# A change to a kernel

A Trainium2 kernel in Tile. Each change is traced through the code before it is run; then its result is given, and at the end why.

## The inputs

From the reference program:

~~~python
kernel_name = 'mk_adj_resnorm_d2_adj_128_db3c4a'
def setup_inputs(seed: int = 0):
    np.random.seed(seed)
    _w = jnp.asarray
    def _rec_inputs():
        import jax
        import jax.numpy as jnp
        _gk = jax.random.key(seed)
        x = -0.003407 + 1.001 * jax.random.normal(jax.random.fold_in(_gk, 1), (2708, 128), jnp.float32)
        _a = jax.random.bernoulli(jax.random.fold_in(_gk, 2), 0.0014771, (2708, 2708))
        _a = jnp.logical_or(_a, jnp.swapaxes(_a, -1, -2))
        _a = jnp.logical_or(_a, jnp.eye(2708, dtype=bool))
        _af = _a.astype(jnp.float32)
        _af = _af * jax.random.uniform(jax.random.fold_in(_gk, 3), (2708, 2708), jnp.float32, 0.05, 5.06092)
        adj = _af
        return x, adj
    x, adj = _rec_inputs()
    def _L0_gnn_setup():
        import jax, jax.numpy as jnp
        import numpy as np
        N = 1024
        D = 128
        H = 8
        key = jax.random.key(seed)
        ks = jax.random.split(key, 7)
        s = (D * H) ** (-0.5)
        return {'x': jax.random.normal(ks[0], (N, D), dtype=jnp.float32), 'spatial_encoding': jax.random.normal(ks[1], (N, N), dtype=jnp.float32), 'edge_encoding': jax.random.normal(ks[2], (N, N), dtype=jnp.float32), 'Wq': jax.random.normal(ks[3], (D * H, D), dtype=jnp.float32) * s, 'Wk': jax.random.normal(ks[4], (D * H, D), dtype=jnp.float32) * s, 'Wv': jax.random.normal(ks[5], (D * H, D), dtype=jnp.float32) * s, 'Wo': jax.random.normal(ks[6], (D, D * H), dtype=jnp.float32) * s}
    _L0_gnn_all = _L0_gnn_setup()
    _L0_gnn_in = {k: v for k, v in _L0_gnn_all.items() if k in ('Wq', 'Wk', 'Wv', 'Wo', )}
    del _L0_gnn_all
    def _L1_gnn_setup():
        import jax, jax.numpy as jnp
        import numpy as np
        N = 16384
        DIM_IN = 128
        DIM_OUT = 128
        HIDDEN = (DIM_IN + DIM_OUT) // 2
        def gcn(x, adj, W, b):
            return adj @ (x @ W) + b
        key = jax.random.key(seed)
        ks = jax.random.split(key, 8)
        s_in = 1.0 / np.sqrt(DIM_IN)
        s_h = 1.0 / np.sqrt(HIDDEN)
        return {'x': jax.random.normal(ks[0], (N, DIM_IN), dtype=jnp.float32), 'adj': jax.random.uniform(ks[1], (N, N), dtype=jnp.float32) * (1.0 / N), 'W2': jax.random.uniform(ks[2], (DIM_IN, HIDDEN), minval=-s_in, maxval=s_in, dtype=jnp.float32), 'b2': jnp.zeros((HIDDEN,), dtype=jnp.float32), 'W4': jax.random.uniform(ks[3], (HIDDEN, DIM_OUT), minval=-s_h, maxval=s_h, dtype=jnp.float32), 'b4': jnp.zeros((DIM_OUT,), dtype=jnp.float32), 'res_w': jax.random.uniform(ks[4], (DIM_OUT, HIDDEN), minval=-s_h, maxval=s_h, dtype=jnp.float32), 'res_b': jax.random.uniform(ks[5], (DIM_OUT,), minval=-s_h, maxval=s_h, dtype=jnp.float32)}
    _L1_gnn_all = _L1_gnn_setup()
    _L1_gnn_in = {k: v for k, v in _L1_gnn_all.items() if k in ('W2', 'b2', 'W4', 'b4', 'res_w', 'res_b', )}
    del _L1_gnn_all
    return {
        "x": x,
        "adj": adj,
        "L0_gnn_Wq": _L0_gnn_in["Wq"],
        "L0_gnn_Wk": _L0_gnn_in["Wk"],
        "L0_gnn_Wv": _L0_gnn_in["Wv"],
        "L0_gnn_Wo": _L0_gnn_in["Wo"],
        "L1_gnn_W2": _L1_gnn_in["W2"],
        "L1_gnn_b2": _L1_gnn_in["b2"],
        "L1_gnn_W4": _L1_gnn_in["W4"],
        "L1_gnn_b4": _L1_gnn_in["b4"],
        "L1_gnn_res_w": _L1_gnn_in["res_w"],
        "L1_gnn_res_b": _L1_gnn_in["res_b"],
    }
~~~

## The kernel

This version passes the check below. Parts that the changes do not touch are left out, as marked.

~~~python
from contextlib import ExitStack
import concourse.bass as bass
import concourse.tile as tile
from concourse import mybir
from concourse.bass import ds, ts
from concourse.masks import make_identity
from concourse._compat import with_exitstack
F32 = mybir.dt.float32
F32R = mybir.dt.float32r
I32 = mybir.dt.int32
AF = mybir.ActivationFunctionType
ALU = mybir.AluOpType
AX = mybir.AxisListType
PSUM = bass.MemoryType.PSUM
DRAM = bass.MemoryType.DRAM
P = 128
H = 8
GB = 4
NB = 512
QB = 452
VW = H + 1
SUM_LOW = 1e-6
SUM_HIGH = 1e30
NEAR_LOW = 1e-30
NEAR_HIGH = 1e18
EPS = 1e-5
def chunks(n, w):
    return [(i, min(w, n - i)) for i in range(0, n, w)]
def interleave(plan, blocks, short, amid=(), bufs=4, patience=0.1):
    SCORES, SAME_ROWS, AFTER_SHORT, SHOWN, PRODUCT, SHORT_PRODUCT, AGAIN, ADD, OVERLAP, COPY, MULTIPLY, HOP = (
        0.40, 0.2, 0.31, 0.15, 0.89, 0.96, 0.80, 1.04, 0.03, 0.56, 3.1, 0.12)
    EXP, EXP_ADDED, EXP_TILE = 0.07, 0.14, 0.37
    PROJECT, TAKE, SPLIT = 0.5, 0.36, 1.0
# ... lines 34 to 90 left out
        wide = any(m == short for m, _ in tiles)
# ... lines 92 to 110 left out
def ends_of(plan, short):
    last = {}
    for i, (pieces, two, _) in enumerate(plan):
        for m in [m for p in pieces for m, _ in p] + [two]:
            last[m] = i
    order = sorted(last, key=lambda m: (last[m], m != short, m))
    return order[0], order[-1]
@with_exitstack
def graph_attention_gcn(ctx: ExitStack, tc: tile.TileContext, x, xT, adj, adjT, adjP,
                        WqT, WkT, WvT, WoT, W2, b2, W4, b4, res_wT, res_b, out):
    nc = tc.nc
    N, D = x.shape
    R = N * D
    NG = D // GB
    MC = chunks(N, P)
    NM = len(MC)
    NBS = chunks(N, NB)
    QBS = chunks(N, QB)
    NU = NM - 1
    SHORT = MC[NU][1]
    assert SHORT <= 32
    TWO_EXP = (2, 3, 5, 8, 10, 12, 14, 17, 20)
    half_scale = 0.5 * D ** -0.5
    const = ctx.enter_context(tc.tile_pool(name="const", bufs=1))
    dram = ctx.enter_context(tc.tile_pool(name="dram", bufs=1, space=DRAM))
    ident = const.tile([P, P], F32, name="ident")
    make_identity(nc, ident)
    qs = dram.tile([4 * H, R], F32, name="qs")
    ks = dram.tile([2 * H, R], F32, name="ks")
    vs = dram.tile([R, H], F32, name="vs")
    os_ = dram.tile([H + 1, R], F32, name="os")
    near_exp = {(b, m): dram.tile([P, QB], F32, name=f"ne{b}_{m}") for b in range(len(QBS)) for m in TWO_EXP}
    ends = const.tile([P, 2, len(QBS) * len(TWO_EXP)], F32, name="ends")
    wo = const.tile([P, H, D], F32, name="wo")
    w2, w4 = (const.tile([P, P], F32, name=f"w{i}") for i in range(2))
    near0 = const.tile([P, N], F32, name="near0")
    ot0 = const.tile([P, H + 1, P], F32, name="ot0")
    x0 = const.tile([P, D], F32, name="x0")
    b2_sb, b4_sb, rb_sb, bias = (const.tile([P, 1], F32, name=f"b{i}") for i in range(4))
# ... lines 150 to 155 left out
    with ExitStack() as s:
        kept = s.enter_context(tc.tile_pool(name="kept", bufs=1))
        raw = s.enter_context(tc.tile_pool(name="raw", bufs=1))
        kpool = s.enter_context(tc.tile_pool(name="kpool", bufs=2))
        qpool = s.enter_context(tc.tile_pool(name="qpool", bufs=2))
        cols = s.enter_context(tc.tile_pool(name="cols", bufs=9))
        twos = s.enter_context(tc.tile_pool(name="twos", bufs=3))
        ecols = s.enter_context(tc.tile_pool(name="ecols", bufs=7))
        k_short = [kept.tile([P, P], F32R, name=f"k_short{i}") for i in range(2)]
        v_short = [kept.tile([P, P], F32, name=f"v_short{i}") for i in range(2)]
        vals = [kept.tile([P, NU, GB * VW], F32, name=f"vals{i}") for i in range(2)]
        v_first = [kept.tile([P, P], F32, name=f"v_first{i}") for i in range(2)]
# ... lines 168 to 192 left out
        def chunks_of(tiles):
            (m, _), (m1, _) = tiles
            return m if m == m1 else (m, m1)
# ... lines 196 to 202 left out
        groups, raw_keys, values, queries, adj_cols, exp_cols, acc = {}, {}, {}, {}, {}, {}, {}
        def load_keys(g, h, queue=nc.sync):
            if h == 0:
                groups[g] = kpool.tile([P, NU, P], F32R, tag="k", name="k"), k_short[g % 2], vals[g % 2], v_short[g % 2]
                raw_keys[g] = raw.tile([P, N], F32R, tag="k_raw", name="k_raw")
            queue.dma_start(raw_keys[g][ds(2 * H * h, 2 * H), :].bitcast(F32), ks[:, ds((GB * g + h // 2) * N, N)])
        def order_keys(g, i, copy=nc.gpsimd.tensor_copy):
            t, (k, kz, _, _) = raw_keys[g], groups[g]
            if i < 8:
                n = P // 8
                copy(k[:, :, ts(i, n)], t[:, ts(i, n * NU)].rearrange("p (q c) -> p c q", c=NU))
            else:
                for j in range(GB):
                    r = ds(32 * j, 32)
                    copy(kz[r, ds(32 * j, SHORT)], t[r, ds(P * NU, SHORT)])
        def load_values(g, j):
            if j == 0:
                values[g] = raw.tile([P, GB, NU * H], F32, tag="v_raw", name="v_raw")
            vz = v_short[g % 2]
            r0 = (GB * g + j) * N
            nc.sync.dma_start(values[g][:, j, :], vs[ds(r0, P * NU), :].rearrange("(p c) e -> p (c e)", c=NU))
            nc.sync.dma_start(vz[ds(32 * j, SHORT), ds(32 * j, H)], vs[ds(r0 + P * NU, SHORT), :])
        def spread_values(g, j):
            to = vals[g % 2].rearrange("p c (j e) -> p j c e", e=VW)
            v = values[g][:, j, :].rearrange("p (c e) -> p c e", e=H)
            nc.gpsimd.tensor_copy(to[:, j, :, :H], v)
            nc.gpsimd.tensor_copy(v_first[g % 2][:, ds(32 * j, H)], v[:, first_chunk, :])
        def load_q(g, b, j, queue=nc.sync):
            n0, nw = QBS[b]
            if j == 0:
                queries[g, b] = qpool.tile([P, QB], F32R, tag="q", name="q")
            queue.dma_start(queries[g, b][ds(32 * j, 32), :nw].bitcast(F32), qs[:, ds((GB * g + j) * N + n0, nw)])
        chunk_rows = adjP.rearrange("(c p) n -> p c n", p=P)
        def load_adj(n, queue=nc.sync):
            g, b, m = loads[n]
            n0, nw = QBS[b]
            if isinstance(m, tuple):
                t = adj_cols[g, b, m] = twos.tile([P, 2, QB], F32, tag="two", name="two")
                x, x1 = ((i + 1) % NM for i in m)
                queue.dma_start(t[:, :, :nw], chunk_rows[:, ds(x, 2, step=x1 - x), ds(n0, nw)])
            elif m < 0 and g > 0:
                t = exp_cols[g, b, -1 - m] = ecols.tile([P, QB], F32, tag="ecol", name="ecol")
                queue.dma_start(t[:, :nw], near_exp[b, -1 - m][:, :nw])
            else:
                t = adj_cols[g, b, m] = cols.tile([P, QB], F32, tag="col", name="col")
# ... lines 248 to 250 left out
        epool = s.enter_context(tc.tile_pool(name="weights", bufs=5))
        ppool = s.enter_context(tc.tile_pool(name="products", bufs=4))
        opool = s.enter_context(tc.tile_pool(name="sums", bufs=2))
        proj = s.enter_context(tc.tile_pool(name="proj", bufs=1))
        ps = s.enter_context(tc.tile_pool(name="ps_s", bufs=2, space=PSUM))
        pq = s.enter_context(tc.tile_pool(name="ps_q", bufs=1, space=PSUM))
        pa = s.enter_context(tc.tile_pool(name="ps_a", bufs=1, space=PSUM))
        s.enter_context(tc.manual_schedule())
        projections = (WkT, ks), (WqT, qs), (WvT, vs)
        FIRST = 2
        assert GB * N <= P * P
        quarters = [(c, i, h) for c in range(FIRST, NM) for i in range(3) for h in range(4)]
        QW = 2 * P
        given = {}
        def flat(t, n=1):
            t = t.rearrange("p a b -> p (a b)")
            return t if n == 1 else t.rearrange("p (n w) -> p n w", n=n)
        def load_quarter(n):
            c, i, h = quarters[n]
            i0, mi = MC[c]
            if i == h == 0:
                given[c] = proj.tile([P, P], F32, tag="xc", name="xc")
                nc.sync.dma_start(given[c][:, :mi], xT[:, ds(i0, mi)])
            given[c, i, h] = proj.tile([P, QW], F32, tag="wc", name="wc")
            nc.sync.dma_start(given[c, i, h], projections[i][0][:, ts(h, QW)])
        def project(n):
# ... lines 277 to 279 left out
            pp = ps.tile([P, 2, NB], F32, tag="s", name="s")
            nc.tensor.matmul(pp[:mi, 0, :QW], given[c][:, :mi], given.pop((c, i, h)), start=True, stop=True)
            a = proj.tile([P, QW], F32, tag="pa", name="pa")[:mi]
            nc.vector.tensor_scalar_mul(a, pp[:mi, 0, :QW], half_scale if i == 1 else 1.0)
            def load():
                if n + 1 < len(quarters):
                    load_quarter(n + 1)
# ... lines 287 to 289 left out
            o = proj.tile([P, 2, QW], F32R, tag="pr", name="pr")[:mi]
            def split():
                nc.gpsimd.tensor_copy(o[:, 0], a)
                nc.gpsimd.tensor_sub(o[:, 1], a, o[:, 0].bitcast(F32))
            def store(l, at):
                nc.sync.dma_start(dst.rearrange("r (i g) -> i r g", g=P)[ds(i0, mi), ds(H * at + 2 * h, 2)],
                                  o[:, l].bitcast(F32).rearrange("p (e g) -> p e g", g=P))
            def stores(l):
                for at in (2 * l, 2 * l + 1) if i == 1 else (l,):
                    store(l, at)
            return [split, load, lambda: stores(0), lambda: stores(1)]
        first_w = flat(epool.tile([P, 8, QB], F32, tag="e", name="e"))
        first_x = flat(ppool.tile([P, 3, QB], F32, tag="w", name="w"))
# ... lines 303 to 307 left out
        warm = ps.tile([P, 2, NB], F32, tag="s", name="s")
        for _ in range(8):
            nc.tensor.matmul(warm[:, 0, :P], ident, ident, start=True, stop=True)
        def project_all(c, i, o):
            f = half_scale if i == 1 else 1.0
            for h in range(2):
                pp = ps.tile([P, 2, NB], F32, tag="s", name="s")[:, 0]
                nc.tensor.matmul(pp, first_x[:, ts(c, P)], first_w[:, ts(2 * i + h, NB)], start=True, stop=True)
                r = ts(h, NB)
                if i == 2:
                    nc.scalar.copy(o[:, r], pp)
                    continue
                hi, lo = (o[:, ds(2 * NB * l + NB * h, NB)] for l in range(2))
                nc.scalar.mul(hi.bitcast(F32R), pp, f)
                nc.vector.scalar_tensor_tensor(lo.bitcast(F32R), pp, f, hi, ALU.mult, ALU.subtract)
        def put(o, c, i, rows, part=0, queue=nc.sync):
            r0, n = rows
            dst, r = projections[i][1], ds(c * P + r0, n)
            if i == 2:
                queue.dma_start(dst.rearrange("(i g) e -> i (g e)", g=P)[r], o[ds(r0, n), : 2 * NB])
                return
            l = part // 2 if i == 1 else part
            queue.dma_start(dst.rearrange("r (i g) -> i r g", g=P)[r, ts(part, H)],
                            o[ds(r0, n), ts(l, 2 * NB)].rearrange("p (e g) -> p e g", g=P))
# ... lines 332 to 334 left out
        k0, q0 = (flat(epool.tile([P, 8, QB], F32, tag="e", name="e")) for _ in range(2))
        v0 = flat(ppool.tile([P, 3, QB], F32, tag="w", name="w"))
# ... lines 337 to 360 left out
        q1 = flat(epool.tile([P, 8, QB], F32, tag="e", name="e"))
# ... lines 362 to 365 left out
        jobs += [lambda: put(v1, 1, 2, whole)]
        def order_first(c, copy):
            copy(groups[0][0][:, ds(c, 3), :], raw_keys[0][:, : P * NU].rearrange("p (q c) -> p c q", c=NU)[:, ds(c, 3), :])
        assert NU == 21
        for c, copy in ((0, nc.vector.tensor_copy), (3, nc.scalar.copy), (6, nc.gpsimd.tensor_copy), (9, nc.vector.tensor_copy),
                        (12, nc.scalar.copy), (15, nc.gpsimd.tensor_copy), (18, nc.gpsimd.tensor_copy)):
# ... lines 372 to 375 left out
        def first_exp(b, m):
            nw = QBS[b][1]
            t = ecols.tile([P, QB], F32, tag="ecol", name="ecol")
            x = b * len(TWO_EXP) + TWO_EXP.index(m)
            nc.scalar.activation(t[:, :nw], adj_cols[0, b, -1 - m][:, :nw], AF.Exp, scale=2.0,
                                 accum_out=ends[:, 1, x : x + 1])
            nc.sync.dma_start(near_exp[b, m][:, :nw], t[:, :nw])
            exp_cols[0, b, m] = t
        def look_at_near(g, b, m):
            x = TWO_EXP.index(m)
            if (len(TWO_EXP) - 1 - x) // 2 == g - NG + 5:
                nc.vector.tensor_reduce(ends[:, 0, ds(b * len(TWO_EXP) + x, 1)], exp_cols[g, b, m][:, : QBS[b][1]],
                                        AX.X, ALU.min)
        def score(to, g, b, m, j):
            nw = QBS[b][1]
            k, kz, _, _ = groups[g]
            q = queries[g, b][:, :nw]
            if m == NU:
                nc.tensor.matmul(to[:, :nw], kz, q, start=True, stop=True)
            else:
                r = ds(32 * j, 32)
                nc.tensor.matmul(to[:, :nw], k[r, m, :], q[r], start=True, stop=True)
        def add_near(e, st, g, b, tiles, at):
            nw = QBS[b][1]
            m = chunks_of(tiles)
            a = adj_cols[g, b, m]
            a = a[:, :, :nw] if isinstance(m, tuple) else a[:, :nw].unsqueeze(1).to_broadcast([P, 2, nw])
            nc.vector.tensor_add(e[:, ds(at, 2), :nw], st[:, :, :nw], a)
        def add_up(g, b, m, tiles):
            nw = QBS[b][1]
            _, _, v, vz = groups[g]
            if m == first_chunk:
                acc[g, b] = pa.tile([P, NB], F32, tag="acc", name="acc")
            a = acc[g, b]
            if m == NU:
                e, t = tiles[0]
                nc.tensor.matmul(a[:, :nw], vz, e[:, t, :nw], start=False, stop=False)
                return
            for j in range(GB):
                e, t = tiles[j]
                if m == first_chunk:
                    nc.tensor.matmul(a[ds(32 * j, 32), :nw], v_first[g % 2][:, ds(32 * j, 32)], e[:, t, :nw],
                                     start=True, stop=False)
                else:
                    nc.tensor.matmul(a[ds(32 * j, VW), :nw], v[:, m, ds(VW * j, VW)], e[:, t, :nw],
                                     start=False, stop=(m == last_chunk))
        def hand_on(g, b):
            n0, nw = QBS[b]
            o = opool.tile([P, QB], F32, tag="o", name="o")
            nc.vector.tensor_copy(o[:, :nw], acc.pop((g, b))[:, :nw])
            last = (g, b) == (NG - 1, len(QBS) - 1)
            def store(j):
                (nc.gpsimd if last else nc.sync).dma_start(os_[:, ds((GB * g + j) * N + n0, nw)], o[ds(32 * j, H + 1), :nw])
            stores = [lambda j=j: store(j) for j in range(GB)]
            while last and stores:
                stores.pop(0)()
            return stores
        where = {}
        assert len(plan) == 9
# ... lines 435 to 440 left out
        for what, n, c, beside in interleave(plan, len(steps) // len(plan), NU, amid, bufs=5):
# ... lines 442 to 459 left out
            if c == 0:
                nq = (g, b + 1) if b + 1 < len(QBS) else (g + 1, 0)
                if 3 <= i < 3 + GB and nq[0] < NG:
                    load_q(*nq, i - 3)
# ... lines 464 to 473 left out
                if g == NG - 1 and i % 2 and early:
                    nc.sync.dma_start(*early.pop(0))
                last = max(loads.index((g, b, x), max(0, loaded - 40)) for x in [chunks_of(p) for p in pieces] + [-1 - two])
                while loaded < min(len(loads), last + 1 + ahead):
                    load_adj(loaded)
                    loaded += 1
                e = epool.tile([P, 8, QB], F32, tag="e", name="e")
                sp = pq.tile([P, 3, NB], F32, tag="p", name="p")
                w = ppool.tile([P, 3, QB], F32, tag="w", name="w")
# ... lines 483 to 485 left out
            st = ps.tile([P, 2, NB], F32, tag="s", name="s")
            for r, (m, j) in enumerate(pieces[c]):
                score(st[:, r], g, b, m, j)
                where.setdefault((g, b, m), {})[j] = e, at + r
# ... lines 490 to 495 left out
            if c == len(pieces) - 1:
                look_at_near(g, b, two)
                if n == len(steps) - 1:
                    quotient = opool.tile([P, QB], F32, tag="o", name="o")[:, :P]
                    nc.vector.reciprocal(quotient, ot0[:, H, :])
                    nc.vector.tensor_mul(ot0[:, :H, :], ot0[:, :H, :], quotient.unsqueeze(1).to_broadcast([P, H, P]))
                nc.scalar.activation(w[:, :, :nw], sp[:, :, :nw], AF.Exp, scale=2.0)
                nc.gpsimd.tensor_mul(w[:, :, :nw], w[:, :, :nw],
                                     exp_cols[g, b, two][:, :nw].unsqueeze(1).to_broadcast([P, 3, nw]))
                nc.scalar.activation(e[:, :at, :nw], e[:, :at, :nw], AF.Exp, scale=2.0)
    keep = ctx.enter_context(tc.tile_pool(name="keep1", bufs=1))
    stat = ctx.enter_context(tc.tile_pool(name="stat", bufs=4))
    rw = keep.tile([P, P], F32, name="rw")
    eps = keep.tile([P, 1], F32, name="eps")
    n_fine = keep.tile([1, 1], I32, name="n_fine")
    def statistics(mv, y, w):
        st = stat.tile([P, nc.vector.BN_STATS_DIM], F32, tag="st", name="st")
        nc.vector.bn_stats(st[:w], y)
        nc.vector.bn_aggr(mv, st[:w])
    def layernorm(to, y, w):
        mv = stat.tile([P, nc.vector.BN_AGGR_DIM], F32, tag="mv", name="mv")
        statistics(mv[:w], y, w)
        sd = stat.tile([P, 1], F32, tag="sd", name="sd")
        nc.scalar.activation(sd[:w], mv[:w, 1:2], AF.Sqrt, bias=eps[:w])
        rs = stat.tile([P, 1], F32, tag="rs", name="rs")
        nc.vector.reciprocal(rs[:w], sd[:w])
        nc.vector.tensor_scalar(to, y, mv[:w, 0:1], rs[:w], ALU.subtract, ALU.mult)
    def finish(s):
        NR = 6
        one = s.enter_context(tc.tile_pool(name="one", bufs=1))
        two = s.enter_context(tc.tile_pool(name="two", bufs=2))
        sb = s.enter_context(tc.tile_pool(name="end", bufs=3))
        rpool = s.enter_context(tc.tile_pool(name="rows", bufs=NR))
        cols = s.enter_context(tc.tile_pool(name="near", bufs=20))
        turned = s.enter_context(tc.tile_pool(name="turned", bufs=1, space=PSUM))
        mixed = s.enter_context(tc.tile_pool(name="mixed", bufs=1, space=PSUM))
        wide = s.enter_context(tc.tile_pool(name="wide", bufs=1, space=PSUM))
        s.enter_context(tc.manual_schedule())
        x1 = one.tile([P, NM, D], F32, name="x1")
        hw = one.tile([P, NM, D], F32, name="hw")
        lhT = one.tile([P, N], F32, name="lhT")
        reach = one.tile([P, 2, NM], F32, name="reach")
        mvs = one.tile([P, NM, nc.vector.BN_AGGR_DIM], F32, name="mvs")
        for t, v in ((eps, EPS), (reach, 1.0), (mvs, 1.0)):
            nc.gpsimd.memset(t, v)
        nc.gpsimd.memset(x1[:, NM - 1, :], 0.0)
        given, rows, turns, made, near = {0: (ot0, x0)}, {0: near0}, {}, {}, {}
        accs = [wide.tile([P, NB], F32, tag=f"acc{k}", name="acc1") for k in range(len(NBS))]
        def load(c):
            i0, w = MC[c]
            ot = sb.tile([P, H + 1, P], F32, tag="ot", name="ot")
            nc.sync.dma_start(ot[:w], o3[ds(i0, w)])
            xt = sb.tile([P, D], F32, tag="xt", name="xt", bufs=4)
            nc.sync.dma_start(xt[:w], x[ds(i0, w), :])
            given[c] = ot, xt
        def load_rows(m):
            m0, mw = MC[m]
            rows[m] = rpool.tile([P, N], F32, tag="rows", name="rows")
            nc.sync.dma_start(rows[m][:mw], adjT[ds(m0, mw), :])
        def divide(c):
            w, ot = MC[c][1], given[c][0] if c else ot0
            if c:
                rd = two.tile([P, P], F32, tag="rd", name="rd")
                nc.vector.reciprocal(rd[:w], ot[:w, H, :])
                nc.vector.tensor_mul(ot[:w, :H, :], ot[:w, :H, :], rd[:w].unsqueeze(1).to_broadcast([w, H, P]))
            for i, op in enumerate((ALU.min, ALU.max)):
                nc.vector.tensor_reduce(reach[:w, i, c : c + 1], ot[:w, H, :], AX.X, op)
        def turn(c, h):
            w, ot = MC[c][1], given[c][0]
            pt = turned.tile([P, 4, P], F32, tag="pt", name="pt")
            for e in range(4):
                nc.tensor.transpose(pt[:, e, :w], ot[:w, 4 * h + e, :], ident[:w, :w])
            turns[c, h] = two.tile([P, 4, P], F32, tag=f"oT{h}", name="oT")
            nc.scalar.copy(turns[c, h][:, :, :w], pt[:, :, :w])
        def mix(c):
            w = MC[c][1]
            made[c] = mixed.tile([P, NB], F32, tag="py", name="py")
            for e in range(H):
                nc.tensor.matmul(made[c][:w, :D], turns[c, e // 4][:, e % 4, :w], wo[:, e, :], start=(e == 0), stop=(e == H - 1))
        def add_x(c):
            w = MC[c][1]
            y = two.tile([P, D], F32, tag="y", name="y")
            nc.vector.tensor_add(y[:w], made.pop(c)[:w, :D], given.pop(c)[1][:w])
            statistics(mvs[:w, c, :], y[:w], w)
            sd = stat.tile([P, 1], F32, tag="sd", name="sd")
            nc.scalar.activation(sd[:w], mvs[:w, c, 1:2], AF.Sqrt, bias=eps[:w])
            rs = stat.tile([P, 1], F32, tag="rs", name="rs")
            nc.vector.reciprocal(rs[:w], sd[:w])
            nc.vector.tensor_scalar(x1[:w, c, :], y[:w], mvs[:w, c, 0:1], rs[:w], ALU.subtract, ALU.mult)
        def spread(m, ks):
            mw = MC[m][1]
            for k in ks:
                n0, nw = NBS[k]
                nc.tensor.matmul(accs[k][:, :nw], x1[:mw, m, :], rows[m][:mw, ds(n0, nw)], start=(m == 0), stop=(m == NM - 1))
        NK = len(NBS)
        resident = {0, *range(NM - NR, NM)}
        wanted = [(k, m) for k in range(NK) for m in range(NM) if m not in resident]
        def fetch(n=1):
            for k, m in wanted[:n]:
                (n0, nw), (m0, mw) = NBS[k], MC[m]
                near[k, m] = cols.tile([P, NB], F32, tag="near", name="near")
                nc.sync.dma_start(near[k, m][:mw, :nw], adjT[ds(m0, mw), ds(n0, nw)])
            del wanted[:n]
        for c in (1, 2):
# ... lines 600 to 602 left out
        for c in range(NM):
            if c + 3 < NM:
                load(c + 3)
            while nrow < NM and nrow <= min(c + 4, max(c + NR - 2, NR)):
                load_rows(nrow)
                nrow += 1
            if c == 5:
                nc.sync.dma_start(rw, res_wT)
            if c == 1:
                spread(0, range(NK))
            turn(c, 0)
            if c > 2:
                spread(c - 2, range(3))
            turn(c, 1)
            if c > 2:
                spread(c - 2, range(3, NK))
# ... lines 619 to 623 left out
            if c == 0:
                divide(0)
            else:
                add_x(c)
        assert nrow == NM
        fetch(20)
        nc.vector.tensor_add(bias, b4_sb, rb_sb)
        spread(NM - 2, range(NK))
        block_chunks = [range(n0 // P, -(-(n0 + nw) // P)) for n0, nw in NBS]
        summed = {}
        def take(k):
            nw = NBS[k][1]
            summed[k] = two.tile([P, NB], F32, tag="summed", name="summed")
            (nc.vector.tensor_copy if k % 2 else nc.scalar.copy)(summed[k][:, :nw], accs[k][:, :nw])
        def hidden(k):
            n0, nw = NBS[k]
            pl = turned.tile([P, NB], F32, tag="pt", name="pl")
            nc.tensor.matmul(pl[:, :nw], w2, summed.pop(k)[:, :nw], start=True, stop=True)
            nc.vector.tensor_scalar(lhT[:, ds(n0, nw)], pl[:, :nw], b2_sb, None, ALU.add)
        def hidden_values(k):
            cs = block_chunks[k]
            ph = mixed.tile([P, 4, P], F32, tag="py", name="ph")
            for c in cs:
                m0, mw = MC[c]
                nc.tensor.matmul(ph[:mw, c - cs[0], :], lhT[:, ds(m0, mw)], w4, start=True, stop=True)
            full = len([c for c in cs if MC[c][1] == P])
            nc.scalar.copy(hw[:, ds(cs[0], full), :], ph[:, :full, :])
            for c in cs[full:]:
                nc.vector.tensor_copy(hw[: MC[c][1], c, :], ph[: MC[c][1], full, :])
        sums2 = {}
        def collect(k, ms, first, last):
            n0, nw = NBS[k]
            if first:
                sums2[k] = wide.tile([P, NB], F32, tag=f"acc{NK - 1 - k}", name="acc2")
            for i, m in enumerate(ms):
                mw = MC[m][1]
                t = rows[m][:mw, ds(n0, nw)] if m in resident else near.pop((k, m))[:mw, :nw]
                nc.tensor.matmul(sums2[k][:, :nw], hw[:mw, m, :], t, start=(first and i == 0), stop=False)
                fetch()
            if last:
                nc.tensor.matmul(sums2[k][:, :nw], rw, lhT[:, ds(n0, nw)], start=False, stop=True)
        embeds = {}
        def embed(k):
            nw = NBS[k][1]
            embeds[k] = two.tile([P, NB], F32, tag="eT", name="eT")
            nc.vector.tensor_scalar(embeds[k][:, :nw], sums2.pop(k)[:, :nw], bias, None, ALU.add)
        def results(k):
            n0, nw = NBS[k]
            cs, eT = block_chunks[k], embeds.pop(k)
            pe = turned.tile([P, 4, P], F32, tag="pt", name="pe")
            for c in cs:
                m0, mw = MC[c]
                nc.tensor.transpose(pe[:mw, c - cs[0], :], eT[:, ds(m0 - n0, mw)], ident)
            y, o = (two.tile([P, 4, D], F32, tag=t, name=t) for t in ("y4", "o4"))
            mv = stat.tile([P, 4, nc.vector.BN_AGGR_DIM], F32, tag="mv4", name="mv4")
            full = len([c for c in cs if MC[c][1] == P])
            parts = [(0, full, P)] + [(c - cs[0], 1, MC[c][1]) for c in cs[full:]]
            for i, n, w in parts:
                nc.vector.tensor_add(y[:w, ds(i, n), :], pe[:w, ds(i, n), :], x1[:w, ds(cs[0] + i, n), :])
            sds, rss = (stat.tile([P, 4], F32, tag=t, name=t) for t in ("sd4", "rs4"))
            for i, n, w in parts:
                for r in range(i, i + n):
                    statistics(mv[:w, r, :], y[:w, r, :], w)
                nc.scalar.activation(sds[:w, ds(i, n)], mv[:w, ds(i, n), 1], AF.Sqrt, bias=eps[:w])
            for i, n, w in parts:
                nc.vector.reciprocal(rss[:w, ds(i, n)], sds[:w, ds(i, n)])
                for r in range(i, i + n):
                    nc.vector.tensor_scalar(o[:w, r, :], y[:w, r, :], mv[:w, r, 0:1], rss[:w, r : r + 1],
                                            ALU.subtract, ALU.mult)
                m0 = MC[cs[0] + i][0]
                (nc.sync if i else nc.scalar).dma_start(out[ds(m0, n * w), :].rearrange("(c p) f -> p c f", p=w), o[:w, ds(i, n), :])
        def judge():
            fine = one.tile([P, 5], F32, name="fine")
            finite = one.tile([P, NM * nc.vector.BN_AGGR_DIM], F32, name="finite")
            nc.vector.tensor_scalar(finite, mvs.rearrange("p c s -> p (c s)"), 0.0, 0.0, ALU.mult, ALU.is_equal)
            nc.vector.tensor_reduce(fine[:, 0:1], finite, AX.X, ALU.min)
            bounds = [(reach[:, 0, :], ALU.min, SUM_LOW, ALU.is_ge), (reach[:, 1, :], ALU.max, SUM_HIGH, ALU.is_le)]
            bounds += [(ends[:, 0, :], ALU.min, NEAR_LOW, ALU.is_ge), (ends[:, 1, :], ALU.max, NEAR_HIGH, ALU.is_le)]
            for i, (a, way, limit, op) in enumerate(bounds):
                end = one.tile([P, 1], F32, name=f"end{i}")
                nc.vector.tensor_reduce(end, a, AX.X, way)
                nc.vector.tensor_scalar(fine[:, 1 + i : 2 + i], end, limit, None, op)
            every, ones = (one.tile([P, 1], F32, name=n) for n in ("every", "ones"))
            nc.vector.tensor_reduce(every, fine, AX.X, ALU.min)
            nc.gpsimd.memset(ones, 1.0)
            pf = mixed.tile([P, NB], F32, tag="py", name="pf")
            nc.tensor.matmul(pf[:1, :1], every, ones, start=True, stop=True)
            nc.vector.tensor_copy(n_fine, pf[:1, :1])
        spread(NM - 1, [5, 4])
        take(5)
        spread(NM - 1, [3])
        take(4)
        hidden(5)
        spread(NM - 1, [2])
        hidden(4)
        take(3)
        spread(NM - 1, [1])
        hidden_values(5)
        take(2)
        spread(NM - 1, [0])
        hidden_values(4)
        take(1)
        order = [*block_chunks[5]]
        for k in range(3, -1, -1):
            hidden(k)
            if k == 1:
                take(0)
            collect(0, order, k == 3, False)
            hidden_values(k)
            order = [*block_chunks[k + 1]]
        collect(0, block_chunks[1], False, False)
        collect(0, block_chunks[0], False, True)
        embed(0)
        for k in range(1, NK):
            collect(k, range(4), True, False)
            results(k - 1)
            collect(k, range(4, NM), False, True)
            embed(k)
            if k == 1:
                judge()
        results(NK - 1)
    with ExitStack() as s:
        finish(s)
    def again(keep):
        x1, xw, hw, ys = (keep.tile([P, NM, D], F32, name=n) for n in ("x1", "xw", "hw", "ys"))
        lhT = keep.tile([P, N], F32, name="lhT")
        nc.gpsimd.memset(ys[:, NM - 1, :], 0.0)
        mvs = keep.tile([P, NM, nc.vector.BN_AGGR_DIM], F32, name="mvs")
        nc.gpsimd.memset(mvs, 1.0)
        def layer0_out(sb, ps, pa):
            o3 = os_.rearrange("e (i g) -> i e g", g=P)
            given, turned, made = {}, {}, {}
            def load(c):
                i0, w = MC[c]
                ot = sb.tile([P, H + 1, P], F32, tag="ot", name="ot")
                nc.sync.dma_start(ot[:w], o3[ds(i0, w)])
                xt = sb.tile([P, D], F32, tag="xt", name="xt")
                nc.sync.dma_start(xt[:w], x[ds(i0, w), :])
                given[c] = ot, xt
            def divide(c):
                w, ot = MC[c][1], given[c][0]
                rd = sb.tile([P, P], F32, tag="rd", name="rd")
                nc.vector.reciprocal(rd[:w], ot[:w, H, :])
                on = sb.tile([P, H, P], F32, tag="on", name="on")
                nc.vector.tensor_mul(on[:w], ot[:w, :H, :], rd[:w].unsqueeze(1).to_broadcast([w, H, P]))
                pt = ps.tile([P, H, P], F32, tag="wide", name="pt")
                for e in range(H):
                    nc.tensor.transpose(pt[:, e, :w], on[:w, e, :], ident[:w, :w])
                turned[c] = sb.tile([P, H, P], F32, tag="oT", name="oT")
                nc.scalar.copy(turned[c][:, :, :w], pt[:, :, :w])
            def project(c):
                w, oT = MC[c][1], turned.pop(c)
                made[c] = pa.tile([P, NB], F32, tag="py", name="py", bufs=2)
                for e in range(H):
                    nc.tensor.matmul(made[c][:w, :D], oT[:, e, :w], wo[:, e, :], start=(e == 0), stop=(e == H - 1))
            def add_x(c):
                w = MC[c][1]
                nc.vector.tensor_add(ys[:w, c, :], made.pop(c)[:w, :D], given.pop(c)[1][:w])
                statistics(mvs[:w, c, :], ys[:w, c, :], w)
# ... lines 783 to 793 left out
            sd, rs = (sb.tile([P, NM], F32, tag=n, name=n) for n in ("sds", "rss"))
            nc.scalar.activation(sd, mvs[:, :, 1], AF.Sqrt, bias=eps)
            nc.vector.reciprocal(rs, sd)
            for c0 in range(0, NM, 4):
                cs = range(c0, min(c0 + 4, NM))
                px = pa.tile([P, 4, P], F32, tag="px", name="px")
                x1T = sb.tile([P, 4, P], F32, tag="x1T", name="x1T")
                pw = pa.tile([P, 4, P], F32, tag="pw", name="pw")
                for c in cs:
                    w = MC[c][1]
                    nc.vector.tensor_scalar(x1[:w, c, :], ys[:w, c, :], mvs[:w, c, 0:1], rs[:w, c : c + 1],
                                            ALU.subtract, ALU.mult)
                    nc.tensor.transpose(px[:, c - c0, :w], x1[:w, c, :], ident[:w, :w])
                full = len([c for c in cs if MC[c][1] == P])
                parts = [(0, full, P)] + [(c - c0, 1, MC[c][1]) for c in cs if MC[c][1] < P]
                for i, n, w in parts:
                    nc.scalar.copy(x1T[:, ds(i, n), :w], px[:, ds(i, n), :w])
                for c in cs:
                    w = MC[c][1]
                    nc.tensor.matmul(pw[:w, c - c0, :], x1T[:, c - c0, :w], w2, start=True, stop=True)
                for i, n, w in parts:
                    nc.scalar.copy(xw[:w, ds(c0 + i, n), :], pw[:w, ds(i, n), :])
        def layer1(s, cols):
            sb = s.enter_context(tc.tile_pool(name="sb2", bufs=3))
            ps = s.enter_context(tc.tile_pool(name="ps2", bufs=2, space=PSUM))
            pa = s.enter_context(tc.tile_pool(name="pa2", bufs=2, space=PSUM))
            def propagate(src, n0, nw, last=None):
                acc = ps.tile([P, NB], F32, tag="wide", name="acc1")
                for m, (m0, mw) in enumerate(MC):
                    t = cols.tile([P, NB], F32, tag="col", name="col1")
                    nc.sync.dma_start(t[:mw, :nw], adjT[ds(m0, mw), ds(n0, nw)])
                    nc.tensor.matmul(acc[:, :nw], src[:mw, m, :], t[:mw, :nw], start=(m == 0),
                                     stop=(last is None and m == NM - 1))
                if last is not None:
                    nc.tensor.matmul(acc[:, :nw], *last, start=False, stop=True)
                return acc
            for n0, nw in NBS:
                acc = propagate(xw, n0, nw)
                nc.vector.tensor_scalar(lhT[:, ds(n0, nw)], acc[:, :nw], b2_sb, None, ALU.add)
                for i, w in chunks(nw, P):
                    ph = pa.tile([P, NB], F32, tag="narrow", name="ph")
                    nc.tensor.matmul(ph[:w, :D], lhT[:, ds(n0 + i, w)], w4, start=True, stop=True)
                    nc.scalar.copy(hw[:w, (n0 + i) // P, :], ph[:w, :D])
            for n0, nw in NBS:
                acc = propagate(hw, n0, nw, (rw, lhT[:, ds(n0, nw)]))
                eT = sb.tile([P, NB], F32, tag="eT", name="eT")
                nc.vector.tensor_scalar(eT[:, :nw], acc[:, :nw], bias, None, ALU.add)
                for i, w in chunks(nw, P):
                    pe = pa.tile([P, NB], F32, tag="narrow", name="pe")
                    nc.tensor.transpose(pe[:w, :D], eT[:, ds(i, w)], ident)
                    y = sb.tile([P, D], F32, tag="y", name="y1")
                    nc.vector.tensor_add(y[:w], pe[:w, :D], x1[:w, (n0 + i) // P, :])
                    o = sb.tile([P, D], F32, tag="xo", name="xo")
                    layernorm(o[:w], y[:w], w)
                    nc.sync.dma_start(out[ds(n0 + i, w), :], o[:w])
        def rest():
            with ExitStack() as s:
                cols = s.enter_context(tc.tile_pool(name="cols1", bufs=24))
                with ExitStack() as t:
                    sb = t.enter_context(tc.tile_pool(name="sb1", bufs=3))
                    ps = t.enter_context(tc.tile_pool(name="ps1", bufs=2, space=PSUM))
                    pa = t.enter_context(tc.tile_pool(name="psa", bufs=1, space=PSUM))
                    t.enter_context(tc.manual_schedule())
                    layer0_out(sb, ps, pa)
                layer1(s, cols)
        rest()
    rows_fine = nc.values_load(n_fine, min_val=0, max_val=P)
    with tc.If(rows_fine < P):
        with ExitStack() as t:
            attention_with_maxima(t, tc, qs, ks, vs, os_, adj, adjT, ident)
        with ExitStack() as t:
            again(t.enter_context(tc.tile_pool(name="keep2", bufs=1)))
def attention_with_maxima(ctx, tc, qs, ks, vs, os_, adj, adjT, ident):
    nc = tc.nc
    N = adj.shape[0]
    R = qs.shape[1]
    MC, NBS = chunks(N, P), chunks(N, NB)
    NM = len(MC)
    row = ctx.enter_context(tc.tile_pool(name="m_row", bufs=2))
    col = ctx.enter_context(tc.tile_pool(name="m_col", bufs=2))
    sb = ctx.enter_context(tc.tile_pool(name="m_sb", bufs=1))
    ep = ctx.enter_context(tc.tile_pool(name="m_e", bufs=2))
    ps = ctx.enter_context(tc.tile_pool(name="m_ps", bufs=2, space=PSUM))
    pa = ctx.enter_context(tc.tile_pool(name="m_pa", bufs=1, space=PSUM))
    with tc.For_i(0, R // N // GB) as g:
        k, kl = (sb.tile([P, N], F32, name=n) for n in ("m_k", "m_kl"))
        q, ql = (sb.tile([P, N], F32, name=n) for n in ("m_q", "m_ql"))
        for t in (k, kl, q, ql):
            nc.gpsimd.memset(t, 0.0)
        for j in range(GB):
            at = ds(g * (GB * N) + j * N, N)
            for src, hi, lo in ((ks, k, kl), (qs, q, ql)):
                nc.sync.dma_start(hi[ds(32 * j, H), :], src[:H, at])
                nc.sync.dma_start(lo[ds(32 * j, H), :], src[ds(src.shape[0] // 2, H), at])
# ... lines 888 to 893 left out
        v = sb.tile([P, NM, P], F32, name="m_v")
# ... lines 895 to 898 left out
        for n0, nw in NBS:
            neg = sb.tile([P, NB // P, P], F32, name="m_neg")
            nc.gpsimd.memset(neg, 0.0)
            for c, (i, w) in enumerate(chunks(nw, P)):
                near = row.tile([P, N], F32, name="m_near")
                nc.sync.dma_start(near[:w], adj[ds(n0 + i, w), :])
                part = sb.tile([P, GB, len(NBS)], F32, name="m_part")
                for m, (m0, mw) in enumerate(NBS):
                    for j in range(GB):
                        st = ps.tile([P, NB], F32, name="m_s")
                        nc.tensor.matmul(st[:w, :mw], q[ds(32 * j, H), ds(n0 + i, w)],
                                         k[ds(32 * j, H), ds(m0, mw)], start=True, stop=True)
                        u = ep.tile([P, NB], F32, name="m_u")
# ... lines 912 to 915 left out
            pn = pa.tile([P, NB], F32, name="m_pn")
            for c, (i, w) in enumerate(chunks(nw, P)):
                nc.tensor.transpose(pn[:, ds(i, w)], neg[:w, c, :], ident[:w, :w])
            qn = sb.tile([P, NB], F32, name="m_qn")
            nc.vector.tensor_add(qn[:, :nw], pn[:, :nw], q[:, ds(n0, nw)])
            acc = pa.tile([P, NB], F32, name="m_acc")
            for m, (m0, mw) in enumerate(MC):
                near = col.tile([P, NB], F32, name="m_cols")
                nc.sync.dma_start(near[:mw, :nw], adjT[ds(m0, mw), ds(n0, nw)])
                for j in range(GB):
                    st = ps.tile([P, NB], F32, name="m_s")
                    nc.tensor.matmul(st[:mw, :nw], kl[ds(32 * j, H + 1), ds(m0, mw)],
                                     qn[ds(32 * j, H + 1), :nw], start=True, stop=True)
                    e = ep.tile([P, NB], F32, name="m_w")
# ... lines 930 to 933 left out
            o = sb.tile([P, NB], F32, name="m_o")
# ... lines 935 to 937 left out
def kernel(x, adj, L0_gnn_Wq, L0_gnn_Wk, L0_gnn_Wv, L0_gnn_Wo, L1_gnn_W2, L1_gnn_b2,
# ... lines 939 to 947 left out
    def by_head(w):
        return np.asarray(w).reshape(d, H, d).transpose(2, 1, 0).reshape(d, H * d)
# ... lines 950 to 968 left out
    for name, a in given.items():
        a = np.ascontiguousarray(a)
        arrays[f"in_{name}"] = a
        args[name] = nc.dram_tensor(f"in_{name}", a.shape, mybir.dt.from_np(a.dtype), kind="ExternalInput").ap()
    args["out"] = nc.dram_tensor("out_0", x.shape, F32, kind="ExternalOutput").ap()
# ... lines 974 to 978 left out
~~~

## The check

Each version is built for the chip and then run in the instruction-level simulator with its race detector on. The run must end, and the outputs must be finite and agree with the reference within bounds. A version can fail by a data race, a semaphore race, a deadlock, NaN or inf, wrong values, a read of memory that it has not written, or a refusal by the build. The simulator fills memory that was never written with NaN and refuses most reads of bytes that still belong to an earlier tile. Tile gives a tile its slot at its first write; tiles of one tag take their slots in the order in which the code first writes them, while other ready work may be reordered; a deadlock over slots is found when the kernel is built.

## Change 1, to the kernel above

~~~diff
--- before.py
+++ after.py
@@ -539,19 +539,30 @@
         for t, v in ((eps, EPS), (reach, 1.0), (mvs, 1.0)):
             nc.gpsimd.memset(t, v)
         nc.gpsimd.memset(x1[:, NM - 1, :], 0.0)
+        four = one.tile([P, 4, 32], F32, name="four")
+        nc.gpsimd.memset(four, 0.0)
         given, rows, turns, made, near = {0: (ot0, x0)}, {0: near0}, {}, {}, {}
         accs = [wide.tile([P, NB], F32, tag=f"acc{k}", name="acc1") for k in range(len(NBS))]
+        short_rounds = [5, 4, 3, 2], [1, 0]
+        row_group = {k: r for ks in short_rounds for r, k in enumerate(ks)}
+        WIDE = 3 * 32 + SHORT
         def load(c):
             i0, w = MC[c]
             ot = sb.tile([P, H + 1, P], F32, tag="ot", name="ot")
             nc.sync.dma_start(ot[:w], o3[ds(i0, w)])
             xt = sb.tile([P, D], F32, tag="xt", name="xt", bufs=4)
-            nc.sync.dma_start(xt[:w], x[ds(i0, w), :])
+            if w < P:
+                nc.gpsimd.memset(xt, 0.0)
+            for r in range(1 if w == P else 4):
+                nc.sync.dma_start(xt[ds(32 * r, w)], x[ds(i0, w), :])
             given[c] = ot, xt
         def load_rows(m):
             m0, mw = MC[m]
             rows[m] = rpool.tile([P, N], F32, tag="rows", name="rows")
-            nc.sync.dma_start(rows[m][:mw], adjT[ds(m0, mw), :])
+            if mw == P:
+                nc.sync.dma_start(rows[m], adjT[ds(m0, mw), :])
+            for k, r in row_group.items() if mw < P else ():
+                nc.sync.dma_start(rows[m][ds(32 * r, mw), ds(*NBS[k])], adjT[ds(m0, mw), ds(*NBS[k])])
         def divide(c):
             w, ot = MC[c][1], given[c][0] if c else ot0
             if c:
@@ -566,14 +577,19 @@
             for e in range(4):
                 nc.tensor.transpose(pt[:, e, :w], ot[:w, 4 * h + e, :], ident[:w, :w])
             turns[c, h] = two.tile([P, 4, P], F32, tag=f"oT{h}", name="oT")
-            nc.scalar.copy(turns[c, h][:, :, :w], pt[:, :, :w])
+            if w == P:
+                nc.scalar.copy(turns[c, h], pt)
+            else:
+                nc.gpsimd.memset(turns[c, h], 0.0)
+                nc.scalar.copy(turns[c, h].rearrange("p e (r i) -> p e r i", r=4)[:, :, :, :w],
+                               pt[:, :, :w].unsqueeze(2).to_broadcast([P, 4, 4, w]))
         def mix(c):
-            w = MC[c][1]
+            w = P if c < NM - 1 else WIDE
             made[c] = mixed.tile([P, NB], F32, tag="py", name="py")
             for e in range(H):
                 nc.tensor.matmul(made[c][:w, :D], turns[c, e // 4][:, e % 4, :w], wo[:, e, :], start=(e == 0), stop=(e == H - 1))
         def add_x(c):
-            w = MC[c][1]
+            w = P if c < NM - 1 else WIDE
             y = two.tile([P, D], F32, tag="y", name="y")
             nc.vector.tensor_add(y[:w], made.pop(c)[:w, :D], given.pop(c)[1][:w])
             statistics(mvs[:w, c, :], y[:w], w)
@@ -583,10 +599,14 @@
             nc.vector.reciprocal(rs[:w], sd[:w])
             nc.vector.tensor_scalar(x1[:w, c, :], y[:w], mvs[:w, c, 0:1], rs[:w], ALU.subtract, ALU.mult)
         def spread(m, ks):
-            mw = MC[m][1]
             for k in ks:
                 n0, nw = NBS[k]
-                nc.tensor.matmul(accs[k][:, :nw], x1[:mw, m, :], rows[m][:mw, ds(n0, nw)], start=(m == 0), stop=(m == NM - 1))
+                nc.tensor.matmul(accs[k][:, :nw], x1[:, m, :], (rows[m])[:, ds(n0, nw)], start=(m == 0), stop=False)
+        def spread_short(ks, to, xs, first=(), last=False):
+            for k in ks:
+                n0, nw = NBS[k]
+                r = ds(32 * row_group[k], SHORT)
+                nc.tensor.matmul(to[k][:, :nw], xs[r, NM - 1, :], rows[NM - 1][r, ds(n0, nw)], start=k in first, stop=last)
         NK = len(NBS)
         resident = {0, *range(NM - NR, NM)}
         wanted = [(k, m) for k in range(NK) for m in range(NM) if m not in resident]
@@ -609,13 +629,13 @@
             if c == 5:
                 nc.sync.dma_start(rw, res_wT)
             if c == 1:
-                spread(0, range(NK))
+                spread(0, range(3))
             turn(c, 0)
-            if c > 2:
-                spread(c - 2, range(3))
+            if c:
+                spread(max(c - 2, 0), {1: [3], 2: [4]}.get(c, range(3)))
             turn(c, 1)
-            if c > 2:
-                spread(c - 2, range(3, NK))
+            if c > 1:
+                spread(c - 2, [5] if c == 2 else range(3, NK))
             mix(c)
             if c == 0:
                 add_x(0)
@@ -628,7 +648,6 @@
         assert nrow == NM
         fetch(20)
         nc.vector.tensor_add(bias, b4_sb, rb_sb)
-        spread(NM - 2, range(NK))
         block_chunks = [range(n0 // P, -(-(n0 + nw) // P)) for n0, nw in NBS]
         summed = {}
         def take(k):
@@ -645,16 +664,23 @@
             ph = mixed.tile([P, 4, P], F32, tag="py", name="ph")
             for c in cs:
                 m0, mw = MC[c]
-                nc.tensor.matmul(ph[:mw, c - cs[0], :], lhT[:, ds(m0, mw)], w4, start=True, stop=True)
+                if mw == P:
+                    nc.tensor.matmul(ph[:, c - cs[0], :], lhT[:, ds(m0, mw)], w4, start=True, stop=True)
+                else:
+                    nc.vector.tensor_copy(four[:, :, :mw], lhT[:, ds(m0, mw)].unsqueeze(1).to_broadcast([P, 4, mw]))
+                    nc.tensor.matmul(ph[:WIDE, c - cs[0], :], four.rearrange("p r i -> p (r i)")[:, :WIDE], w4,
+                                     start=True, stop=True)
             full = len([c for c in cs if MC[c][1] == P])
             nc.scalar.copy(hw[:, ds(cs[0], full), :], ph[:, :full, :])
             for c in cs[full:]:
-                nc.vector.tensor_copy(hw[: MC[c][1], c, :], ph[: MC[c][1], full, :])
+                nc.vector.tensor_copy(hw[:WIDE, c, :], ph[:WIDE, full, :])
         sums2 = {}
+        def begin(k):
+            sums2[k] = wide.tile([P, NB], F32, tag=f"acc{NK - 1 - k}", name="acc2")
         def collect(k, ms, first, last):
             n0, nw = NBS[k]
             if first:
-                sums2[k] = wide.tile([P, NB], F32, tag=f"acc{NK - 1 - k}", name="acc2")
+                begin(k)
             for i, m in enumerate(ms):
                 mw = MC[m][1]
                 t = rows[m][:mw, ds(n0, nw)] if m in resident else near.pop((k, m))[:mw, :nw]
@@ -706,41 +732,46 @@
             every, ones = (one.tile([P, 1], F32, name=n) for n in ("every", "ones"))
             nc.vector.tensor_reduce(every, fine, AX.X, ALU.min)
             nc.gpsimd.memset(ones, 1.0)
-            pf = mixed.tile([P, NB], F32, tag="py", name="pf")
-            nc.tensor.matmul(pf[:1, :1], every, ones, start=True, stop=True)
-            nc.vector.tensor_copy(n_fine, pf[:1, :1])
-        spread(NM - 1, [5, 4])
+            def settle():
+                pf = mixed.tile([P, NB], F32, tag="py", name="pf")
+                nc.tensor.matmul(pf[:1, :1], every, ones, start=True, stop=True)
+                nc.vector.tensor_copy(n_fine, pf[:1, :1])
+            return settle
+        spread(NM - 2, short_rounds[0])
+        spread_short(short_rounds[0], accs, x1, last=True)
         take(5)
-        spread(NM - 1, [3])
         take(4)
+        spread(NM - 2, short_rounds[1])
         hidden(5)
-        spread(NM - 1, [2])
         hidden(4)
         take(3)
-        spread(NM - 1, [1])
+        spread_short(short_rounds[1], accs, x1, last=True)
+        take(2)
         hidden_values(5)
-        take(2)
-        spread(NM - 1, [0])
         hidden_values(4)
-        take(1)
-        order = [*block_chunks[5]]
+        order = [NM - 2]
         for k in range(3, -1, -1):
             hidden(k)
-            if k == 1:
-                take(0)
+            if k >= 2:
+                take(k - 2)
             collect(0, order, k == 3, False)
             hidden_values(k)
             order = [*block_chunks[k + 1]]
+        settle = judge()
         collect(0, block_chunks[1], False, False)
+        for k in range(1, NK):
+            begin(k)
+        for ks in short_rounds:
+            spread_short(ks, sums2, hw, first=range(1, NK))
         collect(0, block_chunks[0], False, True)
         embed(0)
         for k in range(1, NK):
-            collect(k, range(4), True, False)
+            collect(k, range(4), False, False)
+            if k == 1:
+                settle()
             results(k - 1)
-            collect(k, range(4, NM), False, True)
+            collect(k, range(4, NM - 1), False, True)
             embed(k)
-            if k == 1:
-                judge()
         results(NK - 1)
     with ExitStack() as s:
         finish(s)
~~~

### Trace

1. Hunks in order.
- `four` [P,4,32] in `one`, GpSimd memset; `short_rounds`, `row_group` = {5:0, 4:1, 3:2, 2:3, 1:0, 0:1}; `WIDE`.
- `load`: short `xt` zeroed, x copied to partitions 32r.
- `load_rows`: short chunk placed per column block at partition 32·row_group[k].
- `turn`: short `oT` zeroed, broadcast copy out of `pt`.
- `mix`, `add_x`: width WIDE for the last chunk.
- `spread`: full partitions, `stop=False`; new `spread_short` into `accs` or `sums2`.
- Main loop: chunk 0's spreads redistributed; `spread(NM - 2, range(NK))` removed.
- `hidden_values`: `four`, `ph[:WIDE]`, `hw[:WIDE]`.
- `begin`: allocates `sums2[k]`, tag `acc{5-k}`.
- `judge` returns `settle` (tag "py").
- Tail reordered, start flags moved.

2. Numbers. N = 2708 = 21·128 + 20, so NM = 22, SHORT = 20, WIDE = 116. NK = 6, block 5 is 148 wide. `block_chunks` = 0-3, 4-7, 8-11, 12-15, 16-19, 20-21. `resident` = {0, 16..21}. PSUM: six `acc` banks, one "pt", one "py", 8 of 8, unchanged. SBUF grows by 512 bytes per partition.

3. Does each `accs[k]` get every chunk once, with one start?
- c=0: `if c:` and `if c > 1` are false, no spread.
- c=1: `spread(0, range(3))`, then `spread(0, [3])`.
- c=2: `spread(0, [4])`, `spread(0, [5])`.
- c=3: chunk 1 on 0-2, then 3-5. c=21: chunk 19 likewise.
Chunk 0 starts all six banks, the last at c=2, before chunk 1 at c=3. Chunk 20 arrives by `spread(NM - 2, short_rounds[0])` and `short_rounds[1]`, chunk 21 by two `spread_short(..., last=True)` calls. `take(5)`, `take(4)`, `take(3)`, `take(2)` follow the first, `take(1)`, `take(0)` the second. All 22 chunks are counted, and `spread` never sees m=21.

4. Are the short operands written where they are read? `rows[21]` is written at partitions 32r..32r+19, columns NBS[k]; `spread_short` reads `rows[NM - 1][r, ds(n0, nw)]` with the same `row_group[k]`. Chunk 21 no longer passes through `collect`: `order` starts at `[NM - 2]`, continues with blocks 4, 3, 2, then 1 and 0, and the later calls use `range(4, NM - 1)`. So `rows[m][:mw]` is never read for m=21, where the bytes at partitions 0-19 are missing for k=0, 2, 3, 4.

5. `x1[:, 21]`. `turns` holds node i at column 32r+i, zero in the gaps. `made[:116]` therefore has four copies with zero gap rows; `xt` matches after its memset and four disjoint DMAs. Gap rows give y=0, mean 0, variance 0, sd = sqrt(1e-5), x1 = 0, and `mvs` stays finite for `judge`. `results(5)` reads `x1[:20, 21]`, the r=0 copy. The copy's source `pt[:, :, :w]` covers just what the transposes wrote; both patterns are partition plus three free dims. The memsets are GpSimd on SBUF, which is legal. The diff's context shows `add_x(0)` right after `mix(0)`, ahead of its reader at c=1.

6. `hw[:, 21]`. `hidden(5)` writes `lhT[:, 2560:2708]`, then `hidden_values(5)` copies columns 2688-2707 four times into `four`, whose gaps are zero. `ph[:116, 1]` is written with `start=True` beside `ph[:, 0]`; each is a single-matmul group, so clearing bits loses no sum. `hw[:116, 21]` is written before `spread_short(ks, sums2, hw)`. The ScalarE and VectorE reads of `ph` share one tile, which Tile serialises by bank.

7. `sums2` flags and coverage. `sums2[0]` starts at chunk 20 (k==3), adds 16-19, 12-15, 8-11, 4-7, then 21 with `start=False` since 0 is outside `range(1, NK)`, then 0-3 and `rw`. Each `hw` block precedes its use: `hidden_values(4)` before k=2, (3) before k=1, (2) before k=0, (1) and (0) before the two calls after the loop. `sums2[1..5]` start in `spread_short` over all 128 partitions and `nw` columns, then add 0-20. The total is 22 chunks each.

8. Slots. `sums2[k]` takes tag `acc{5-k}` at its first write, after every `take`. "summed" has 2 slots: tile 3 needs `hidden(5)`, tile 2 `hidden(4)`, tile 1 `hidden(3)`, tile 0 `hidden(2)`, each written earlier in the code. "py": `pf` is now first written after `ph` of block 0 has been copied out. "near": `wanted` holds 6·15 = 90 entries, 20 prefetched, one more per matmul. For k=0 the pops run 12-15, 8-11, 4-7, 1-3, all within the first 15, and every later fetch waits only on a pop of an earlier block or chunk. By k=1 the list is 20+21 = 41 deep, against the 30 needed. No cycle forms.

9. `judge()` moved earlier reads `mvs`, `reach`, `ends`. `mvs` and `reach` are complete after the loop over c, `ends` after the attention stage. `settle` reads `every` and `ones`, written in `judge`.

10. Row tiles. Each `spread_short` matmul has K=20 at partition 32r, so it is a row tile. The Trainium skill, "PSUM — Partial Sum Buffer", states that different row tiles cannot write one bank at once and software must order them; Tile gives two TensorE instructions queue order only. Within a round, each k has its own bank: acc5, 4, 3, 2 on row groups 0-3. The question is any one bank written from two different row groups.
- First pass: bank acc k gets row group row_group[k] once, after full-array matmuls.
- Second pass: bank acc(5-k) gets row_group[k]; between the passes lies `take`, which reads the bank and gates the new tile.
- Round two of `sums2`: k=1 on group 0 into acc4, k=0 on group 1 into acc5; round one wrote acc0-3.
No bank sees two short tiles within one tile's life.

11. Neighbours of the short matmuls. `spread(20, [5,4,3,2])` ends on acc2, and the short writes run acc5, 4, 3, 2. `collect(0, block_chunks[0])` writes acc5 with a full-array matmul directly after the group-1 short write into acc5. The measured collision concerns different row tiles of one tiling mode. The full matmul occupies all rows, group 1 included, and the Trainium skill, "TensorE: Matmul & The Clock Gate", states that matmuls start and end in program order, with overlap arising from differing row groups. The two share rows 32-51, so they are not disjoint tiles. The same reading covers `collect(1, ...)` into acc4. The skill does not measure a mixed-mode pair explicitly.

12. Operand starts: `xs[r]` and `rows[r]` both begin at 0, 32, 64 or 96 with 20 rows, output at partition 0. The loop tail in lines 619-623 is only partly visible and is not altered.

13. Weighing. Coverage, start flags, initialised bytes and slot order all close on printed lines. The riskiest new access is the short row-tile write into `sums2[0]` followed at once by a full matmul into the same bank; it is closed by `r = ds(32 * row_group[k], SHORT)` giving one short tile per bank, with the follower overlapping its rows in program order. The residual risk is a race report there. The forecast is a pass.

Verdict before the run: it passes the check (chance of passing: 80 in 100).

### Result

The version passed the check. It also gave the right result on a Trainium2 chip.

## Why change 1 passed

A near version read memory that it had not written, or went out of bounds:

~~~text
RuntimeError: Attempt to read data for sbuf tensor oT_71841 (id: 9894) accessed memory that's potentially conflicting with
  - oT_71753 (line 577, id: 9880)
~~~

From that version to this one:

~~~diff
--- before.py
+++ after.py
@@ -552,4 +552,6 @@
             nc.sync.dma_start(ot[:w], o3[ds(i0, w)])
             xt = sb.tile([P, D], F32, tag="xt", name="xt", bufs=4)
+            if w < P:
+                nc.gpsimd.memset(xt, 0.0)
             for r in range(1 if w == P else 4):
                 nc.sync.dma_start(xt[ds(32 * r, w)], x[ds(i0, w), :])
@@ -579,4 +581,5 @@
                 nc.scalar.copy(turns[c, h], pt)
             else:
+                nc.gpsimd.memset(turns[c, h], 0.0)
                 nc.scalar.copy(turns[c, h].rearrange("p e (r i) -> p e r i", r=4)[:, :, :, :w],
                                pt[:, :, :w].unsqueeze(2).to_broadcast([P, 4, 4, w]))
~~~

The weakest place is the widened read of the short chunk. With SHORT = 20 and WIDE = 116, `mix` reads `turns[c, e // 4][:, e % 4, :w]` over 116 columns, while the broadcast copy writes only columns 32r to 32r+19. Columns 20-31, 52-63 and 84-95, 36 in all, are written only by `nc.gpsimd.memset(turns[c, h], 0.0)`.

The near version lacked that line. Its message names `oT_71841` in conflict with `oT_71753`, an earlier tile likely in the same slot, since `two` has `bufs=2`. The message does not name the reader; it is likely the matmul in `mix`. The rule comes from the check and the message: most reads of bytes that still belong to an earlier tile are refused, and this one was. Before the change, `mix` read `:w` with `w = MC[c][1]`, exactly what the copy wrote.

`nc.gpsimd.memset(xt, 0.0)` does the same for the gap partitions that `add_x` reads through `given.pop(c)[1][:w]`; a version lacking only that line was not run.

The gap rows of `x1` are not read by `spread_short`, and only the statistics of the gap rows of `y` reach `judge`, through `mvs`, so stale finite bytes would likely not change the output on a chip (not run). With both memsets they are zero, and this version also gave the right result on the chip.

The trace in hindsight. Step 5 closed the risk that the near version exposes, the unwritten gaps in `turns`, and the like gaps in `xt`, which the message does not name. Step 13 ranked the row-tile write above it.

Step 8 is false in "after every `take`": `sums2[0]` is first written at k=3, before `take(0)` at k=2. It needs only `take(5)`, which frees its tag `acc5`, so the conclusion stands. The counts 116, 90, 21 and 41 hold.

Step 9's claim that `ends` is complete, and the loop tail of step 12, rested partly on left-out lines. Step 11 inferred the mixed-mode pair without a measurement. The pass shows that no race was reported there, and the chip run gave right values.

To carry over. When a short chunk is replicated at partitions or columns 32 apart and a later operand is widened to span all copies, list the gap ranges and find the instruction that writes them in that same pool tile before the wide read.
